# Cross-attention plus top-2 MoE block in raw Bass: software-pipelined token tiles, on-chip routing lists, and gather/scatter-add expert passes

A Trainium2 kernel in raw Bass, reviewed for correctness before it was run.

## The reference

~~~python
import numpy as np
import jax
import jax.numpy as jnp
def _softmax(x, axis=-1):
    return jax.nn.softmax(x, axis=axis)
def _gelu(x):
    return jax.nn.gelu(x, approximate=True)
def _silu(x):
    return jax.nn.silu(x)
def _sigmoid(x):
    return jax.nn.sigmoid(x)
def _layernorm(x, axis=-1, eps=1e-05):
    m = jnp.mean(x, axis=axis, keepdims=True)
    v = jnp.var(x, axis=axis, keepdims=True)
    return (x - m) / jnp.sqrt(v + eps)
def _scatter_add(tgt, idx, src, axis=0):
    return tgt.at[idx].add(src)
def _segment_sum(src, seg, n):
    return jax.ops.segment_sum(src, seg, n)
kernel_name = 'mk_xattn_ffn_d1_seqx_r4_84614f'
def setup_inputs(seed: int=0):
    np.random.seed(seed)
    _w = jnp.asarray
    def _rec_inputs():
        import jax
        import jax.numpy as jnp
        _rk = jax.random.key(seed)
        x = 7.22e-05 + 1 * jax.random.normal(jax.random.fold_in(_rk, 1), (8, 512, 512), jnp.float32)
        _lenS = 512 - jax.random.randint(jax.random.fold_in(_rk, 7), (8,), 0, max(1, 512 // 4) + 1, jnp.int32)
        _lenS2 = 64 - jax.random.randint(jax.random.fold_in(_rk, 8), (8,), 0, max(1, 64 // 4) + 1, jnp.int32)
        _ctx_512P = jax.random.normal(jax.random.fold_in(_rk, 11), (8, 16, 128), jnp.float32)
        _ctx_512c = jax.random.dirichlet(jax.random.fold_in(_rk, 511), 0.3 * jnp.ones((16,), jnp.float32), (8, 64))
        _ctx_512t = jnp.einsum('bsk,bkd->bsd', _ctx_512c, _ctx_512P)
        _ctx_512t = _ctx_512t * jax.lax.rsqrt(jnp.mean(jnp.square(_ctx_512t)) + 1e-12) * 0.953939
        ctx_512 = -0.000514642 + 1.00011 * (_ctx_512t + 0.3 * jax.random.normal(jax.random.fold_in(_rk, 611), (8, 64, 128), jnp.float32))
        return (x, ctx_512)
    x, ctx_512 = _rec_inputs()
    def _L0_xattn_setup():
        import jax, jax.numpy as jnp
        import numpy as np
        B, S, H, NH, L = (2, 512, 512, 16, 128)
        HD = H // NH
        key = jax.random.key(seed)
        k1, k2, k3, k4, k5 = jax.random.split(key, 5)
        scale = 0.02
        return {'q': jax.random.normal(k1, (B, S, H), dtype=jnp.float32), 'latent_kv': jax.random.normal(k2, (B, S, L), dtype=jnp.float32), 'Wq': jax.random.normal(k3, (H, H), dtype=jnp.float32) * scale, 'Wkv_expand': jax.random.normal(k4, (2 * H, L), dtype=jnp.float32) * scale, 'Wout': jax.random.normal(k5, (H, H), dtype=jnp.float32) * scale}
    _L0_xattn_all = _L0_xattn_setup()
    _L0_xattn_in = {k: v for k, v in _L0_xattn_all.items() if k in ('Wq', 'Wkv_expand', 'Wout')}
    del _L0_xattn_all
    def _L0_ffn_setup():
        import jax, jax.numpy as jnp
        import numpy as np
        H = 512
        E = 8
        K = 2
        I = 256
        NS = 1
        B, S = (2, 512)
        key = jax.random.key(seed)
        ks = jax.random.split(key, 12)
        std = 0.02
        return {'hidden_states': jax.random.normal(ks[0], (B, S, H), dtype=jnp.float32), 'router_w': jax.random.normal(ks[1], (E, H), dtype=jnp.float32) * std, 'wg': jax.random.normal(ks[2], (E, H, I), dtype=jnp.float32) * std, 'wu': jax.random.normal(ks[3], (E, H, I), dtype=jnp.float32) * std, 'wd': jax.random.normal(ks[4], (E, I, H), dtype=jnp.float32) * std, 'sg_w': jax.random.normal(ks[5], (H, I * NS), dtype=jnp.float32) * std, 'sg_b': jnp.zeros((I * NS,), dtype=jnp.float32), 'su_w': jax.random.normal(ks[6], (H, I * NS), dtype=jnp.float32) * std, 'su_b': jnp.zeros((I * NS,), dtype=jnp.float32), 'sd_w': jax.random.normal(ks[7], (I * NS, H), dtype=jnp.float32) * std, 'sd_b': jnp.zeros((H,), dtype=jnp.float32)}
    _L0_ffn_all = _L0_ffn_setup()
    _L0_ffn_in = {k: v for k, v in _L0_ffn_all.items() if k in ('router_w', 'wg', 'wu', 'wd', 'sg_w', 'sg_b', 'su_w', 'su_b', 'sd_w', 'sd_b')}
    del _L0_ffn_all
    return {'x': x, 'ctx_512': ctx_512, 'L0_xattn_Wq': _L0_xattn_in['Wq'], 'L0_xattn_Wkv_expand': _L0_xattn_in['Wkv_expand'], 'L0_xattn_Wout': _L0_xattn_in['Wout'], 'L0_ffn_router_w': _L0_ffn_in['router_w'], 'L0_ffn_wg': _L0_ffn_in['wg'], 'L0_ffn_wu': _L0_ffn_in['wu'], 'L0_ffn_wd': _L0_ffn_in['wd'], 'L0_ffn_sg_w': _L0_ffn_in['sg_w'], 'L0_ffn_sg_b': _L0_ffn_in['sg_b'], 'L0_ffn_su_w': _L0_ffn_in['su_w'], 'L0_ffn_su_b': _L0_ffn_in['su_b'], 'L0_ffn_sd_w': _L0_ffn_in['sd_w'], 'L0_ffn_sd_b': _L0_ffn_in['sd_b']}
def reference(x, ctx_512, L0_xattn_Wq, L0_xattn_Wkv_expand, L0_xattn_Wout, L0_ffn_router_w, L0_ffn_wg, L0_ffn_wu, L0_ffn_wd, L0_ffn_sg_w, L0_ffn_sg_b, L0_ffn_su_w, L0_ffn_su_b, L0_ffn_sd_w, L0_ffn_sd_b):
    import jax
    import jax.numpy as jnp
    def _L0_xattn_ref(q, latent_kv, Wq, Wkv_expand, Wout):
        import jax, jax.numpy as jnp
        import numpy as np
        B, S, H, NH, L = (2, 512, 512, 16, 128)
        HD = H // NH
        b, sq, _ = q.shape
        sk = latent_kv.shape[1]
        qp = q @ Wq.T
        kv = latent_kv @ Wkv_expand.T
        k, v = jnp.split(kv, 2, axis=-1)
        qh = qp.reshape(b, sq, NH, HD).transpose(0, 2, 1, 3)
        kh = k.reshape(b, sk, NH, HD).transpose(0, 2, 1, 3)
        vh = v.reshape(b, sk, NH, HD).transpose(0, 2, 1, 3)
        inv_sqrt_d = 1.0 / jnp.sqrt(jnp.float32(HD))
        scores = jnp.einsum('bhqd,bhkd->bhqk', qh, kh) * inv_sqrt_d
        causal = jnp.tril(jnp.ones((sq, sk), dtype=bool))
        scores = jnp.where(causal, scores, jnp.finfo(scores.dtype).min)
        attn = jax.nn.softmax(scores, axis=-1)
        out = jnp.einsum('bhqk,bhkd->bhqd', attn, vh)
        out = out.transpose(0, 2, 1, 3).reshape(b, sq, H)
        return out @ Wout.T
    def _L0_ffn_ref(hidden_states, router_w, wg, wu, wd, sg_w, sg_b, su_w, su_b, sd_w, sd_b):
        import jax, jax.numpy as jnp
        import numpy as np
        H = 512
        E = 8
        K = 2
        I = 256
        NS = 1
        B, S = (2, 512)
        x = hidden_states.reshape(-1, H)
        T = x.shape[0]
        logits = x @ router_w.T
        scores, top_idx = jax.lax.top_k(logits, K)
        comb = jnp.zeros((T, E), dtype=x.dtype).at[jnp.arange(T)[:, None], top_idx].set(scores)
        g = jnp.einsum('td,edi->eti', x, wg)
        u = jnp.einsum('td,edi->eti', x, wu)
        h = jax.nn.silu(g) * u
        y = jnp.einsum('eti,eid->etd', h, wd)
        moe_out = jnp.einsum('etd,te->td', y, comb)
        se = jax.nn.silu(x @ sg_w + sg_b) * (x @ su_w + su_b) @ sd_w + sd_b
        out = (moe_out + se).reshape(hidden_states.shape)
        return out
    x = x + _L0_xattn_ref(_layernorm(x, axis=-1), ctx_512, L0_xattn_Wq, L0_xattn_Wkv_expand, L0_xattn_Wout)
    x = x + _L0_ffn_ref(_layernorm(x, axis=-1), L0_ffn_router_w, L0_ffn_wg, L0_ffn_wu, L0_ffn_wd, L0_ffn_sg_w, L0_ffn_sg_b, L0_ffn_su_w, L0_ffn_su_b, L0_ffn_sd_w, L0_ffn_sd_b)
    return x
_drawn_inputs = setup_inputs
def setup_inputs(seed=0):
    import zlib
    import numpy as np
    out = dict(_drawn_inputs(seed))
    spreads = {'L0_ffn_sg_b': (0.0, 0.8), 'L0_ffn_su_b': (0.0, 0.8), 'L0_ffn_sd_b': (0.0, 0.1)}
    factors = {'L0_xattn_Wq': 23.894}
    for name, (base, spread) in spreads.items():
        noise = np.random.default_rng([zlib.crc32(name.encode()), seed]).standard_normal(out[name].shape)
        drawn = base * np.exp(spread * noise) if base else spread * noise
        out[name] = jnp.asarray(drawn.astype(out[name].dtype))
    for name, factor in factors.items():
        out[name] = (out[name] * factor).astype(out[name].dtype)
    return out
~~~

## The kernel

A first version; none has passed the check yet.

The kernel computes layernorm, causal cross-attention, a second layernorm, a shared gated FFN and a top-2 mixture of eight experts for 4096 tokens, all in fp32. Thirty-two token tiles run through a pipeline up to four tiles deep, spread over five engines and ordered by hand-written semaphores. Block-diagonal K and V tiles let one matmul serve several heads, and a ones column in V yields the softmax sums. One-hot matmuls then build per-expert token lists, and 72 expert slots gather normalized rows, run the selected expert and scatter-add weighted results into the output.

~~~python
import concourse.bass as bass
from concourse import mybir
from contextlib import ExitStack
F32 = mybir.dt.float32
I32 = mybir.dt.int32
U32 = mybir.dt.uint32
ALU = mybir.AluOpType
ACT = mybir.ActivationFunctionType
AX = mybir.AxisListType
P = 128
B, S, H = 8, 512, 512
NH, HD = 16, 32
SK, L = 64, 128
E, I = 8, 256
C = H // P
CI = I // P
PAIRS = NH // 2
HPC = P // HD
TPB = S // P
T = B * S // P
TOKENS = T * P
SLOTS = 2 * T + E
VW = HD + 1
EPS = 1e-5
BIG = 3.4e38
FAR = 8192.0
SCALE = float(HD) ** -0.5
AHEAD = 3
GU = C * 2 * I
WE = GU + CI * H
EARLY = 5
def xattn_moe(nc, x, ctxT, wqT, wkT, wvT, woT, routerT, experts, shared, sh_b, sd_b, out):
    xn_dram = nc.dram_tensor("normed_tokens", [TOKENS, H], F32, kind="Internal").ap()
    stack = ExitStack()
    with stack:
        def sb(name, shape, dt=F32):
            return stack.enter_context(nc.sbuf_tensor(name, shape, dt))
        def sem(name):
            return stack.enter_context(nc.semaphore(name))
        w_exp = sb("w_exp", [P, E, WE])
        w_sh = sb("w_sh", [P, WE])
        w_q = sb("w_q", [P, C, H])
        w_o = sb("w_o", [P, C, H])
        w_r = sb("w_r", [P, C, E])
        k_size = B * C * HPC * SK
        k_flat = w_exp[:, :, :].rearrange("p e w -> p (e w)")[:, E * WE - k_size:]
        k_bd = k_flat.rearrange("p (b c h k) -> p b c h k", b=B, c=C, h=HPC)
        v_bd = sb("v_bd", [P, B, PAIRS, 2, VW])
        ident = sb("ident", [P, P])
        sh_bias = sb("sh_bias", [P, 2 * I])
        sd_bias = sb("sd_bias", [P, H])
        mask = sb("mask", [P, SK])
        minus_half = sb("minus_half", [P, 1])
        ones_row = sb("ones_row", [1, P])
        x_in = sb("x_in", [P, 4, H])
        xn1 = sb("xn1", [P, H])
        xn1T = sb("xn1T", [P, C, P])
        qT = sb("qT", [P, C, P])
        probs = sb("probs", [P, NH, SK])
        probsT = sb("probsT", [P, PAIRS, P])
        attn = sb("attn", [P, NH, HD])
        attnT = sb("attnT", [P, C, P])
        x1 = sb("x1", [P, H])
        x1b = sb("x1b", [P, 2, H])
        xn2 = sb("xn2", [P, 2, H])
        xn2T = sb("xn2T", [P, C, P])
        gate_up = sb("gate_up", [P, 2 * I])
        tanh_g = sb("tanh_g", [P, I])
        hid = sb("hid", [P, I])
        hidT = sb("hidT", [P, CI, P])
        base = sb("base", [P, 2, H])
        stats = sb("stats", [P, 2, 6])
        moments = sb("moments", [P, 2, 2])
        rstd = sb("rstd", [P, 2, 2])
        recip = sb("recip", [P, NH])
        head_max = sb("head_max", [P, NH])
        logits = sb("logits", [P, T, E])
        gather_at = sb("gather_at", [P, SLOTS], U32)
        add_at = sb("add_at", [P, SLOTS], U32)
        weight_at = sb("weight_at", [P, SLOTS])
        expert_of = sb("expert_of", [1, SLOTS], I32)
        gather_now = sb("gather_now", [P, 4], U32)
        add_now = sb("add_now", [P, 2], U32)
        v_flat = v_bd[:, :, :, :, :].rearrange("p b r h w -> p (b r h w)")
        TE = T * E
        def scratch(n):
            return v_flat[:, n * TE:(n + 1) * TE]
        (eq, oneh1, oneh2, second, both, totals, ones_te, cum, before, rank_all, selected,
         steps128, rev) = [scratch(n) for n in range(13)]
        te = dict(t=T, e=E)
        small = sb("small", [P, 8 * T])
        picked = sb("picked", [P, 6, 2, T])
        picked_i = sb("picked_i", [P, 2, 2, T], I32)
        tri = xn1[:, 0:P]
        ones_pp = xn1[:, P:2 * P]
        iota_p = xn1[:, 2 * P:3 * P]
        iota_s = xn1[:, 3 * P:3 * P + SLOTS]
        token_no = small[:, 0:T]
        hot_lo = probs[:, :, :].rearrange("p h k -> p (h k)")[:, 0:4 * P].rearrange("p (n q) -> p n q", n=4)
        hot_hi = probsT[:, :, :].rearrange("p r q -> p (r q)")[:, 0:8 * SLOTS].rearrange(
            "p (n v s) -> p n v s", n=4, v=2)
        le_tab = x_in[0:1, :, :].rearrange("p a h -> p (a h)")[:, 0:SLOTS * E].rearrange("p (s e) -> p s e", e=E)
        y = base
        silu_g = tanh_g
        ctx_sb = x_in[:, 0:2, :].rearrange("p a h -> p (a h)").rearrange("p (b d k) -> p b d k", b=B, d=2)
        wk_sb = x_in[:, 2, :]
        wv_sb = x_in[:, 3, :]
        bias_rows = base[0:1, :, :]
        psum = stack.enter_context(nc.psum_tensor("psum", [P, 8, 512], F32))
        def bank(n, k=1):
            return psum[:, n:n + k, :].rearrange("p n w -> p (n w)")
        ctx_in = sem("ctx_in")
        waits_met = sem("waits_met")
        wq_in, wo_in, wsh_in, experts_in, experts_late_in = [sem(n) for n in (
            "wq_in", "wo_in", "wsh_in", "experts_in", "experts_late_in")]
        const_made, const_ready, kv_zeroed = sem("const_made"), sem("const_ready"), sem("kv_zeroed")
        k_mm, bias_mm, v_mm, bias_copied, kv_copied, v_copied = [sem(n) for n in (
            "k_mm", "bias_mm", "v_mm", "bias_copied", "kv_copied", "v_copied")]
        x_loaded = [sem(f"x_loaded{i}") for i in range(4)]
        ln1_chain, ln1_var, ln1_rstd, ln2_chain, ln2_var, ln2_rstd, ln1_eps, ln2_eps = [sem(n) for n in (
            "ln1_chain", "ln1_var", "ln1_rstd", "ln2_chain", "ln2_var", "ln2_rstd", "ln1_eps", "ln2_eps")]
        xn1_ready, xn1T_mm, xn1T_ready, q_mm, qT_ready = [sem(n) for n in (
            "xn1_ready", "xn1T_mm", "xn1T_ready", "q_mm", "qT_ready")]
        scores_mm, masked, max_ready, shifted, probs_ready = [sem(n) for n in (
            "scores_mm", "masked", "max_ready", "shifted", "probs_ready")]
        probsT_mm, probsT_ready, av_mm, recip_ready, attn_ready = [sem(n) for n in (
            "probsT_mm", "probsT_ready", "av_mm", "recip_ready", "attn_ready")]
        attnT_mm, attnT_ready, proj_mm, x1_ready, x1b_ready = [sem(n) for n in (
            "attnT_mm", "attnT_ready", "proj_mm", "x1_ready", "x1b_ready")]
        xn2_ready, xn2T_mm, xn2T_ready, gu_mm, gu_ready, tanh_ready = [sem(n) for n in (
            "xn2_ready", "xn2T_mm", "xn2T_ready", "gu_mm", "gu_ready", "tanh_ready")]
        hid_chain, hid_ready, hidT_mm, hidT_ready, down_mm, base_ready = [sem(n) for n in (
            "hid_chain", "hid_ready", "hidT_mm", "hidT_ready", "down_mm", "base_ready")]
        xn2_stored = [sem(f"xn2_stored{i}") for i in range(2)]
        base_stored = [sem(f"base_stored{i}") for i in range(2)]
        route_const, route_chain, both_ready, rank_mm = [sem(n) for n in (
            "route_const", "route_chain", "both_ready", "rank_mm")]
        hot_ready, hot_used, list_ready = [sem(n) for n in (
            "hot_ready", "hot_used", "list_ready")]
        gather_set, add_set = sem("gather_set"), sem("add_set")
        gathered = [sem(f"gathered{i}") for i in range(4)]
        xg_mm, xgT_ready, egu_mm, silu_ready, ehid_ready, ehidT_mm, ehidT_ready, edown_mm, y_ready, y_added = [
            sem(n) for n in ("xg_mm", "xgT_ready", "egu_mm", "silu_ready", "ehid_ready", "ehidT_mm",
                             "ehidT_ready", "edown_mm", "y_ready", "y_added")]
        def live(tile):
            return not isinstance(tile, int) or 0 <= tile < T
        def wait(eng, semaphore, value):
            if not isinstance(value, int) or value > 0:
                eng.wait_ge(semaphore, value)
        def plain(eng):
            eng.sem_inc(waits_met, 1)
        def over_tiles(eng, step, behind):
            for b in range(2):
                for j in range(TPB):
                    step(b, j)
            with eng.Fori(2, B) as b:
                for j in range(TPB):
                    step(b, j)
            for j in range(behind):
                step(B, j)
        def elive(tile):
            return not isinstance(tile, int) or 0 <= tile < SLOTS
        def over_list(eng, step, behind):
            for j in range(4):
                step(0, j)
            with eng.Fori(1, SLOTS // 4) as q:
                for j in range(4):
                    step(q, j)
            for j in range(behind):
                step(SLOTS // 4, j)
        block = stack.enter_context(nc.Block())
        @block.sync
        def _(sp):
            sp.dma_start(ctx_sb[:, :, 0, :], ctxT).then_inc(ctx_in, 16)
            sp.dma_start(ctx_sb[:, :, 1, :], ctxT).then_inc(ctx_in, 16)
            sp.dma_start(wk_sb, wkT).then_inc(ctx_in, 16)
            sp.dma_start(wv_sb, wvT).then_inc(ctx_in, 16)
            sp.dma_start(bias_rows[:, 0, :], sh_b).then_inc(ctx_in, 16)
            sp.dma_start(bias_rows[:, 1, :], sd_b).then_inc(ctx_in, 16)
            sp.dma_start(w_q[:, :, :], wqT).then_inc(wq_in, 16)
            sp.dma_start(w_r[:, :, :], routerT).then_inc(wq_in, 16)
            sp.wait_ge(v_mm, B)
            def step(b, j):
                tile = TPB * b + j
                wait(sp, x1_ready, tile - 3)
                sp.dma_start(x_in[:, j, :], x[bass.ds(tile * P, P), :]).then_inc(x_loaded[j], 16)
            def weights(b, j):
                if b == 0 and j == 1:
                    sp.dma_start(w_o[:, :, :], woT).then_inc(wo_in, 16)
                    sp.dma_start(w_sh[:, :], shared).then_inc(wsh_in, 16)
                if b == 1 and j == 0:
                    for e in range(EARLY):
                        sp.dma_start(w_exp[:, e, :], experts[:, e, :]).then_inc(experts_in, 16)
            for b in range(2):
                for j in range(TPB):
                    step(b, j)
                    weights(b, j)
            with sp.Fori(2, B) as b:
                for j in range(TPB):
                    step(b, j)
            sp.wait_ge(scores_mm, T)
            for e in range(EARLY, E):
                sp.dma_start(w_exp[:, e, :], experts[:, e, :]).then_inc(experts_late_in, 16)
        @block.gpsimd
        def _(pool):
            pool.memset(ident[:, :], 0.0).then_inc(const_made, 1)
            pool.memset(mask[:, :], BIG).then_inc(const_made, 1)
            pool.memset(minus_half[:, :], -0.5).then_inc(const_made, 1)
            pool.memset(ones_row[:, :], 1.0).then_inc(const_ready, 1)
            pool.wait_ge(const_made, 3)
            pool.affine_select(out=ident[:, :], in_=ident[:, :], compare_op=ALU.not_equal, fill=1.0, base=0,
                               pattern=[[-1, P]], channel_multiplier=1).then_inc(const_ready, 1)
            pool.affine_select(out=mask[:, :], in_=mask[:, :], compare_op=ALU.is_ge, fill=-BIG, base=0,
                               pattern=[[-1, SK]], channel_multiplier=1).then_inc(const_ready, 1)
            pool.memset(k_flat, 0.0).then_inc(kv_zeroed, 1)
            def inv_std(which, tile, var, eps_added, out_sem):
                pool.wait_ge(var, tile + 1)
                plain(pool)
                pool.tensor_scalar(rstd[:, which, 0:1], moments[:, which, 1:2], EPS, None, ALU.add).then_inc(eps_added, 1)
                pool.wait_ge(eps_added, tile + 1)
                pool.tensor_tensor(rstd[:, which, 1:2], rstd[:, which, 0:1], minus_half[:, :],
                                   ALU.pow).then_inc(out_sem, 1)
            pool.wait_ge(bias_copied, 2)
            def step(b, j):
                tile = TPB * b + j
                t3 = tile - 3
                if live(t3):
                    inv_std(1, t3, ln2_var, ln2_eps, ln2_rstd)
                if live(tile):
                    inv_std(0, tile, ln1_var, ln1_eps, ln1_rstd)
                if live(t3):
                    pool.wait_ge(x1_ready, t3 + 1)
                    wait(pool, base_ready, t3 - 1)
                    pool.tensor_tensor(x1b[:, (j - 3) % 2, :], x1[:, :], sd_bias[:, :], ALU.add).then_inc(x1b_ready, 1)
            over_tiles(pool, step, 3)
            pool.wait_ge(av_mm, T)
            pool.wait_ge(xn1T_mm, T)
            pool.memset(tri, 1.0).then_inc(route_const, 1)
            pool.memset(ones_pp, 1.0).then_inc(route_const, 1)
            pool.wait_ge(route_const, 1)
            pool.affine_select(out=tri, in_=tri, compare_op=ALU.is_ge, fill=0.0, base=-1,
                               pattern=[[1, P]], channel_multiplier=-1).then_inc(route_const, 1)
            pool.iota(iota_p, pattern=[[1, P]], base=0, channel_multiplier=0,
                      allow_small_or_imprecise_dtypes=True).then_inc(route_const, 1)
            pool.iota(iota_s, pattern=[[1, SLOTS]], base=0, channel_multiplier=0,
                      allow_small_or_imprecise_dtypes=True).then_inc(route_const, 1)
            pool.iota(token_no, pattern=[[P, T]], base=1, channel_multiplier=1,
                      allow_small_or_imprecise_dtypes=True).then_inc(route_const, 1)
            pool.iota(rev.rearrange("p (t e) -> p t e", **te), pattern=[[0, T], [-1, E]], base=E, channel_multiplier=0,
                      allow_small_or_imprecise_dtypes=True).then_inc(route_const, 1)
            pool.iota(steps128.rearrange("p (e t) -> p e t", **te), pattern=[[0, E], [P, T]], base=0,
                      channel_multiplier=0, allow_small_or_imprecise_dtypes=True).then_inc(route_const, 1)
            pool.wait_ge(list_ready, 1)
            for i in range(2):
                pool.wait_ge(xn2_stored[i], 16 * T // 2)
                pool.wait_ge(base_stored[i], 16 * T // 2)
            def gather(tile, ring):
                wait(pool, xg_mm, tile - 3)
                pool.tensor_copy(gather_now[:, ring:ring + 1], gather_at[:, bass.ds(tile, 1)]).then_inc(gather_set, 1)
                pool.wait_ge(gather_set, tile + 1)
                plain(pool)
                pool.indirect_dma_start(x_in[:, ring, :], None, xn_dram,
                                        bass.IndirectOffsetOnAxis(gather_now[:, ring:ring + 1], 0)).then_inc(gathered[ring], 16)
            def add(tile, ring):
                pool.tensor_copy(add_now[:, ring:ring + 1], add_at[:, bass.ds(tile, 1)]).then_inc(add_set, 1)
                pool.wait_ge(add_set, tile + 1)
                pool.wait_ge(y_ready, tile + 1)
                wait(pool, y_added, 16 * tile)
                plain(pool)
                pool.indirect_dma_start(out, bass.IndirectOffsetOnAxis(add_now[:, ring:ring + 1], 0),
                                        y[:, ring, :], None, bounds_check=TOKENS - 1, oob_is_err=False,
                                        compute_op=ALU.add).then_inc(y_added, 16)
            for t in range(8):
                gather(t, t % 4)
                if t >= 6:
                    add(t - 6, t % 2)
            with pool.Fori(2, SLOTS // 4) as q:
                for j in range(4):
                    gather(4 * q + j, j)
                    add(4 * q + (j - 6), j % 2)
            for t in range(SLOTS, SLOTS + 6):
                add(t - 6, t % 2)
            pool.wait_ge(y_added, 16 * SLOTS)
        @block.scalar
        def _(act):
            act.wait_ge(bias_mm, 2)
            act.activation(sh_bias[:, :], bank(4), ACT.Copy).then_inc(bias_copied, 1)
            act.activation(sd_bias[:, :], bank(5), ACT.Copy).then_inc(bias_copied, 1)
            def step(b, j):
                tile = TPB * b + j
                t2, t3, t4 = tile - 2, tile - 3, tile - 4
                if live(t2):
                    act.wait_ge(probsT_mm, t2 + 1)
                    act.activation(probsT[:, :, :], bank(2, 2), ACT.Copy).then_inc(probsT_ready, 1)
                if live(t3):
                    act.wait_ge(xn2T_mm, t3 + 1)
                    act.activation(xn2T[:, :, :], bank(4), ACT.Copy).then_inc(xn2T_ready, 1)
                    act.wait_ge(xn2_ready, t3 + 1)
                    act.dma_start(xn_dram[bass.ds(t3 * P, P), :], xn2[:, (j - 3) % 2, :]
                                  ).then_inc(xn2_stored[(j - 3) % 2], 16)
                if live(tile):
                    act.wait_ge(xn1T_mm, tile + 1)
                    act.activation(xn1T[:, :, :], bank(5), ACT.Copy).then_inc(xn1T_ready, 1)
                if live(tile - 1):
                    act.wait_ge(shifted, tile)
                    act.activation(probs[:, :, :], probs[:, :, :], ACT.Exp, scale=SCALE).then_inc(probs_ready, 1)
                if live(t4):
                    act.wait_ge(base_ready, t4 + 1)
                    act.dma_start(out[bass.ds(t4 * P, P), :], base[:, j % 2, :]).then_inc(base_stored[j % 2], 16)
                if live(t3):
                    act.wait_ge(gu_ready, t3 + 1)
                    act.activation(tanh_g[:, :], gate_up[:, 0:I], ACT.Tanh, scale=0.5).then_inc(tanh_ready, 1)
                if live(t2):
                    act.wait_ge(attnT_mm, t2 + 1)
                    act.activation(attnT[:, :, :], bank(6), ACT.Copy).then_inc(attnT_ready, 1)
                if live(tile):
                    act.wait_ge(q_mm, tile + 1)
                    act.activation(qT[:, :, :], bank(7), ACT.Copy).then_inc(qT_ready, 1)
                if live(t3):
                    act.wait_ge(hidT_mm, t3 + 1)
                    act.activation(hidT[:, :, :], psum[:, 3, 0:I], ACT.Copy).then_inc(hidT_ready, 1)
                    act.activation(logits[:, bass.ds(t3, 1), :], psum[:, 3, I:I + E], ACT.Copy).then_inc(hidT_ready, 1)
            over_tiles(act, step, 4)
            def estep(q, j):
                t = 4 * q + j
                if elive(t - 1):
                    act.wait_ge(egu_mm, t)
                    act.activation(silu_g[:, :], psum[:, 1, 0:I], ACT.Silu).then_inc(silu_ready, 1)
                if elive(t):
                    act.wait_ge(xg_mm, t + 1)
                    act.activation(xn2T[:, :, :], bank(0), ACT.Copy).then_inc(xgT_ready, 1)
                if elive(t - 1):
                    act.wait_ge(ehidT_mm, t)
                    act.activation(hidT[:, :, :], psum[:, 2, 0:I], ACT.Copy).then_inc(ehidT_ready, 1)
            over_list(act, estep, 1)
        @block.vector
        def _(dve):
            dve.memset(v_bd[:, :, :, :, :], 0.0).then_inc(kv_zeroed, 1)
            dve.wait_ge(kv_zeroed, 2)
            dve.memset(v_bd[0:SK, :, :, 0, HD:VW], 1.0).then_inc(kv_copied, 1)
            dve.memset(v_bd[SK:P, :, :, 1, HD:VW], 1.0).then_inc(kv_copied, 1)
            dve.wait_ge(k_mm, 1)
            for c in range(C):
                for h in range(HPC):
                    rows = slice(HD * h, HD * h + HD)
                    dve.tensor_copy(k_bd[rows, :, c, h, :],
                                    psum[rows, c, :].rearrange("p (b k) -> p b k", b=B)).then_inc(kv_copied, 1)
            for b in range(B):
                dve.wait_ge(v_mm, b + 1)
                for h in range(2):
                    rows = slice(SK * h, SK * h + SK)
                    dve.tensor_copy(v_bd[rows, b, :, h, 0:HD], psum[rows, 6 + b % 2, :].rearrange(
                        "p (r h d) -> p r h d", h=2, d=HD)[:, :, h, :]).then_inc(v_copied, 1)
            def stage_stats(which, src, chain, var, tile):
                dve.bn_stats(stats[:, which, :], src).then_inc(chain, 1)
                dve.wait_ge(chain, tile + 1)
                plain(dve)
                dve.bn_aggr(moments[:, which, :], stats[:, which, :]).then_inc(var, 1)
            def step(b, j):
                tile = TPB * b + j
                t1, t2, t3, t4 = tile - 1, tile - 2, tile - 3, tile - 4
                if live(t3):
                    dve.wait_ge(proj_mm, t3 + 1)
                    wait(dve, x1b_ready, t3)
                    dve.tensor_tensor(x1[:, :], bank(2), x_in[:, (j - 3) % 4, :], ALU.add).then_inc(x1_ready, 1)
                    dve.wait_ge(x1_ready, t3 + 1)
                    stage_stats(1, x1[:, :], ln2_chain, ln2_var, t3)
                if live(tile):
                    dve.wait_ge(x_loaded[j], 16 * (b + 1))
                    stage_stats(0, x_in[:, j, :], ln1_chain, ln1_var, tile)
                if live(t3):
                    uses = (TPB // 2) * b + (j - 3) // 2
                    wait(dve, xn2_stored[(j - 3) % 2], 16 * uses)
                    dve.wait_ge(ln2_rstd, t3 + 1)
                    dve.tensor_scalar(xn2[:, (j - 3) % 2, :], x1[:, :], moments[:, 1, 0:1], rstd[:, 1, 1:2],
                                      ALU.subtract, ALU.mult).then_inc(xn2_ready, 1)
                if live(tile):
                    dve.wait_ge(ln1_rstd, tile + 1)
                    wait(dve, xn1T_mm, tile)
                    dve.tensor_scalar(xn1[:, :], x_in[:, j, :], moments[:, 0, 0:1], rstd[:, 0, 1:2],
                                      ALU.subtract, ALU.mult).then_inc(xn1_ready, 1)
                if live(t4):
                    dve.wait_ge(down_mm, t4 + 1)
                    dve.wait_ge(x1b_ready, t4 + 1)
                    uses = (TPB // 2) * (b - 1) + j // 2
                    wait(dve, base_stored[j % 2], 16 * uses)
                    dve.tensor_tensor(base[:, j % 2, :], bank(5), x1b[:, j % 2, :], ALU.add).then_inc(base_ready, 1)
                if live(t1):
                    dve.wait_ge(scores_mm, t1 + 1)
                    wait(dve, probsT_mm, t1)
                    scores = bank(0, 2).rearrange("p (h k) -> p h k", k=SK)
                    if (j - 1) % TPB == 0:
                        dve.tensor_tensor(probs[:, :, :], scores, mask[:, None, :].to_broadcast([P, NH, SK]),
                                          ALU.min).then_inc(masked, 1)
                        dve.wait_ge(masked, b + 1)
                        scores = probs[:, :, :]
                    dve.tensor_reduce(head_max[:, :], scores, AX.X, ALU.max).then_inc(max_ready, 1)
                    dve.wait_ge(max_ready, t1 + 1)
                    dve.tensor_tensor(probs[:, :, :], scores, head_max[:, :, None].to_broadcast([P, NH, SK]),
                                      ALU.subtract).then_inc(shifted, 1)
                if live(t2):
                    dve.wait_ge(av_mm, t2 + 1)
                    av = psum[:, 6:8, 0:4 * 2 * VW].rearrange("p n (q w) -> p n q w", w=VW)
                    dve.reciprocal(recip[:, :].rearrange("p (n q) -> p n q", n=2), av[:, :, :, HD]).then_inc(recip_ready, 1)
                    dve.wait_ge(recip_ready, t2 + 1)
                    wait(dve, attnT_mm, t2)
                    dve.tensor_tensor(attn[:, :, :].rearrange("p (n q) d -> p n q d", n=2), av[:, :, :, 0:HD],
                                      recip[:, :].rearrange("p (n q) -> p n q", n=2)[:, :, :, None].to_broadcast(
                                          [P, 2, NH // 2, HD]), ALU.mult).then_inc(attn_ready, 1)
                if live(t3):
                    dve.wait_ge(gu_mm, t3 + 1)
                    dve.tensor_tensor(gate_up[:, :], bank(4), sh_bias[:, :], ALU.add).then_inc(gu_ready, 1)
                    dve.wait_ge(tanh_ready, t3 + 1)
                    dve.scalar_tensor_tensor(tanh_g[:, :], tanh_g[:, :], 1.0, gate_up[:, 0:I],
                                             ALU.add, ALU.mult).then_inc(hid_chain, 1)
                    dve.wait_ge(hid_chain, t3 + 1)
                    wait(dve, hidT_mm, t3)
                    dve.scalar_tensor_tensor(hid[:, :], tanh_g[:, :], 0.5, gate_up[:, I:2 * I],
                                             ALU.mult, ALU.mult).then_inc(hid_ready, 1)
            dve.wait_ge(bias_copied, 2)
            dve.wait_ge(const_ready, 3)
            over_tiles(dve, step, 4)
            links = [0]
            def link(ins):
                links[0] += 1
                ins.then_inc(route_chain, 1)
                dve.wait_ge(route_chain, links[0])
            def by_te(a):
                return a.rearrange("p (t e) -> p t e", **te)
            def by_et(a):
                return a.rearrange("p (e t) -> p e t", **te)
            def over_e(a):
                return a[:, :, None].to_broadcast([P, T, E])
            dve.wait_ge(hidT_ready, 2 * T)
            dve.wait_ge(route_const, 8)
            lg = logits[:, :, :]
            best = picked[:, 0, :, :]
            top = small[:, 2 * T:3 * T]
            def pick(values, k, oneh):
                link(dve.tensor_reduce(best[:, k, :], values, AX.X, ALU.max))
                link(dve.tensor_tensor(by_te(eq), values, over_e(best[:, k, :]), ALU.is_equal))
                link(dve.tensor_tensor(eq, eq, rev, ALU.mult))
                link(dve.tensor_reduce(top, by_te(eq), AX.X, ALU.max))
                link(dve.tensor_tensor(by_te(oneh), by_te(eq), over_e(top), ALU.is_equal))
            pick(lg, 0, oneh1)
            link(dve.scalar_tensor_tensor(second, oneh1, -BIG, logits[:, :, :].rearrange("p t e -> p (t e)"),
                                          ALU.mult, ALU.add))
            pick(by_te(second), 1, oneh2)
            dve.tensor_tensor(both, oneh1, oneh2, ALU.add).then_inc(both_ready, 1)
            link(dve.memset(ones_te, 1.0))
            link(dve.memset(by_et(ones_te)[:, :, 0:1], 0.0))
            dve.wait_ge(rank_mm, 1)
            rank = psum[:, 0, 0:TE]
            link(dve.tensor_copy(by_et(totals), by_te(psum[:, 0, TE:2 * TE]).rearrange("p t e -> p e t")))
            link(dve.tensor_tensor_scan(cum, ones_te, totals, 0.0, ALU.mult, ALU.add))
            link(dve.tensor_tensor(before, cum, totals, ALU.subtract))
            link(dve.tensor_tensor(by_te(rank_all), by_te(rank), by_et(before).rearrange("p e t -> p t e"), ALU.add))
            n_tiles, t_cum, t_before, ones_e = [small[:, 3 * T + 8 * n:3 * T + 8 * n + E] for n in range(4)]
            link(dve.tensor_tensor(by_et(eq), by_et(cum)[:, :, T - 1:T].to_broadcast([P, E, T]), by_et(steps128), ALU.is_gt))
            link(dve.tensor_reduce(n_tiles, by_et(eq), AX.X, ALU.add))
            link(dve.memset(ones_e, 1.0))
            link(dve.tensor_tensor_scan(t_cum, ones_e, n_tiles, 0.0, ALU.mult, ALU.add))
            link(dve.tensor_tensor(t_before, t_cum, n_tiles, ALU.subtract))
            link(dve.tensor_tensor(le_tab, t_cum[0:1, None, :].to_broadcast([1, SLOTS, E]),
                                   iota_s[0:1, :, None].to_broadcast([1, SLOTS, E]), ALU.is_le))
            exp_f = small[0:1, 4 * T:4 * T + SLOTS]
            link(dve.tensor_reduce(exp_f, le_tab, AX.X, ALU.add))
            link(dve.tensor_scalar(expert_of[:, :], exp_f, float(E - 1), None, ALU.min))
            within, first, lo, hi = [picked[:, n, :, :] for n in (1, 2, 3, 4)]
            for k, oneh in enumerate((oneh1, oneh2)):
                link(dve.tensor_tensor(selected, oneh, rank_all, ALU.mult))
                link(dve.tensor_reduce(within[:, k, :], by_te(selected), AX.X, ALU.add))
                link(dve.tensor_tensor(by_te(selected), by_te(oneh), t_before[:, None, :].to_broadcast([P, T, E]), ALU.mult))
                link(dve.tensor_reduce(first[:, k, :], by_te(selected), AX.X, ALU.add))
            link(dve.tensor_copy(picked_i[:, 0, :, :], within))
            link(dve.tensor_scalar(picked_i[:, 1, :, :], picked_i[:, 0, :, :], P - 1, None, ALU.bitwise_and))
            link(dve.tensor_copy(lo, picked_i[:, 1, :, :]))
            link(dve.tensor_scalar(picked_i[:, 1, :, :], picked_i[:, 0, :, :], 7, None, ALU.arith_shift_right))
            link(dve.tensor_copy(hi, picked_i[:, 1, :, :]))
            link(dve.tensor_tensor(hi, hi, first, ALU.add))
            def hot(t, k, n):
                col = bass.ds(t, 1)
                dve.tensor_scalar(hot_lo[:, n, :], iota_p, lo[:, k, col], None, ALU.is_equal)
                dve.tensor_scalar(hot_hi[:, n, 0, :], iota_s, hi[:, k, col], token_no[:, col], ALU.is_equal, ALU.mult)
                dve.tensor_scalar(hot_hi[:, n, 1, :], iota_s, hi[:, k, col], best[:, k, col],
                                  ALU.is_equal, ALU.mult).then_inc(hot_ready, 1)
            for t in range(2):
                for k in range(2):
                    hot(t, k, 2 * t + k)
            with dve.Fori(1, T // 2) as pair:
                for i in range(2):
                    for k in range(2):
                        dve.wait_ge(hot_used, 4 * pair + (2 * i + k - 3))
                        hot(2 * pair + i, k, 2 * i + k)
            dve.wait_ge(hot_used, 2 * T)
            token1 = psum[:, 1, 0:SLOTS]
            fl = [hid[:, n * SLOTS:(n + 1) * SLOTS] for n in range(3)]
            link(dve.tensor_copy(weight_at[:, :], psum[:, 1, SLOTS:2 * SLOTS]))
            link(dve.tensor_scalar(fl[0], token1, 1.0, 0.0, ALU.subtract, ALU.max))
            link(dve.tensor_copy(gather_at[:, :], fl[0]))
            link(dve.tensor_scalar(fl[1], token1, 0.0, FAR, ALU.is_equal, ALU.mult))
            link(dve.tensor_tensor(fl[2], fl[1], fl[0], ALU.add))
            dve.tensor_copy(add_at[:, :], fl[2]).then_inc(list_ready, 1)
            def estep(q, j):
                t = 4 * q + j
                if elive(t - 1):
                    dve.wait_ge(silu_ready, t)
                    wait(dve, ehidT_mm, t - 1)
                    dve.tensor_tensor(hid[:, :], psum[:, 1, I:2 * I], silu_g[:, :], ALU.mult).then_inc(ehid_ready, 1)
                if elive(t - 2):
                    dve.wait_ge(edown_mm, t - 1)
                    wait(dve, y_added, 16 * (t - 3))
                    dve.tensor_scalar(y[:, j % 2, :], bank(3), weight_at[:, bass.ds(t - 2, 1)], None,
                                      ALU.mult).then_inc(y_ready, 1)
            dve.wait_ge(list_ready, 1)
            for i in range(2):
                dve.wait_ge(base_stored[i], 16 * T // 2)
            over_list(dve, estep, 2)
        @block.tensor
        def _(pe):
            pe.wait_ge(ctx_in, 6 * 16)
            pe.wait_ge(const_ready, 3)
            for c in range(C):
                last = pe.matmul(psum[:, c, :].rearrange("p (b k) -> p b k", b=B), wk_sb[:, c * P:(c + 1) * P],
                                 ctx_sb[:, :, 0, :], start=True, stop=True)
            last.then_inc(k_mm, 1)
            for n in range(2):
                pe.matmul(bank(4 + n), ones_row[:, :], bias_rows[:, n, :], start=True, stop=True).then_inc(bias_mm, 1)
            for b in range(B):
                wait(pe, v_copied, 2 * (b - 1))
                pe.matmul(bank(6 + b % 2), ctx_sb[:, b, :, :].rearrange("p d k -> p (d k)"), wv_sb,
                          start=True, stop=True).then_inc(v_mm, 1)
            def transposes(dst, src, n, done):
                for c in range(n):
                    last = pe.transpose(dst[:, c * P:(c + 1) * P], src[:, c * P:(c + 1) * P], ident[:, :])
                last.then_inc(done, 1)
            def product(dst, lhsT, rhs, n, done):
                for c in range(n):
                    last = pe.matmul(dst, lhsT[:, c, :], rhs[c], start=(c == 0), stop=(c == n - 1))
                if done is not None:
                    last.then_inc(done, 1)
            w_gu = [w_sh[:, c * 2 * I:(c + 1) * 2 * I] for c in range(C)]
            w_down = [w_sh[:, GU + c * H:GU + (c + 1) * H] for c in range(CI)]
            def step(b, j):
                tile = TPB * b + j
                t1, t2, t3 = tile - 1, tile - 2, tile - 3
                if live(t2):
                    pe.wait_ge(probs_ready, t2 + 1)
                    wait(pe, x1_ready, t3 + 1)
                    wait(pe, hidT_ready, 2 * (t3))
                    transposes(bank(2, 2), probs[:, :, :].rearrange("p h k -> p (h k)"), PAIRS, probsT_mm)
                if live(t1):
                    pe.wait_ge(qT_ready, t1 + 1)
                    wait(pe, shifted, t1)
                    if isinstance(t1, int) and t1 == 0:
                        pe.wait_ge(kv_copied, 2 + C * HPC)
                    batch = b + (j - 1) // TPB
                    for c in range(C):
                        last = pe.matmul(psum[:, c // 2, (c % 2) * 2 * P:(c % 2) * 2 * P + 2 * P], qT[:, c, :],
                                         k_bd[:, bass.ds(batch, 1), c, :, :].rearrange("p o h k -> p (o h k)"),
                                         start=True, stop=True)
                    last.then_inc(scores_mm, 1)
                if live(t3):
                    pe.wait_ge(xn2_ready, t3 + 1)
                    wait(pe, gu_ready, t3)
                    transposes(bank(4), xn2[:, (j - 3) % 2, :], C, xn2T_mm)
                if live(t2):
                    pe.wait_ge(probsT_ready, t2 + 1)
                    wait(pe, attnT_ready, t2)
                    wait(pe, qT_ready, t1 + 1 if live(t1) else T)
                    if isinstance(t2, int) and t2 == 0:
                        pe.wait_ge(v_copied, 2 * B)
                    batch = b + (j - 2) // TPB
                    for r in range(PAIRS):
                        col = (r % 4) * 2 * VW
                        last = pe.matmul(psum[:, 6 + r // 4, col:col + 2 * VW], probsT[:, r, :],
                                         v_bd[:, bass.ds(batch, 1), r, :, :].rearrange("p o h w -> p (o h w)"),
                                         start=True, stop=True)
                    last.then_inc(av_mm, 1)
                if live(tile):
                    pe.wait_ge(xn1_ready, tile + 1)
                    wait(pe, base_ready, tile - 3)
                    transposes(bank(5), xn1[:, :], C, xn1T_mm)
                if live(t3):
                    pe.wait_ge(xn2T_ready, t3 + 1)
                    if isinstance(t3, int) and t3 == 0:
                        pe.wait_ge(wsh_in, 16)
                    product(bank(4), xn2T, w_gu, C, gu_mm)
                if live(t2):
                    pe.wait_ge(attn_ready, t2 + 1)
                    transposes(bank(6), attn[:, :, :].rearrange("p h d -> p (h d)"), C, attnT_mm)
                if live(tile):
                    pe.wait_ge(xn1T_ready, tile + 1)
                    if isinstance(tile, int) and tile == 0:
                        pe.wait_ge(wq_in, 2 * 16)
                    for o in range(C):
                        for c in range(C):
                            last = pe.matmul(psum[:, 7, o * P:(o + 1) * P], w_q[:, c, o * P:(o + 1) * P],
                                             xn1T[:, c, :], start=(c == 0), stop=(c == C - 1))
                    last.then_inc(q_mm, 1)
                if live(t3):
                    pe.wait_ge(hid_ready, t3 + 1)
                    wait(pe, probsT_ready, t2 + 1 if live(t2) else T)
                    product(psum[:, 3, I:I + E], xn2T, [w_r[:, c, :] for c in range(C)], C, None)
                    transposes(psum[:, 3, :], hid, CI, hidT_mm)
                if live(t2):
                    pe.wait_ge(attnT_ready, t2 + 1)
                    if isinstance(t2, int) and t2 == 0:
                        pe.wait_ge(wo_in, 16)
                    product(bank(2), attnT, [w_o[:, c, :] for c in range(C)], C, proj_mm)
                if live(t3):
                    pe.wait_ge(hidT_ready, 2 * t3 + 1)
                    wait(pe, xn1T_ready, tile + 1 if live(tile) else T)
                    product(bank(5), hidT, w_down, CI, down_mm)
            over_tiles(pe, step, 3)
            pe.wait_ge(both_ready, 1)
            pe.wait_ge(route_const, 3)
            pe.wait_ge(shifted, T)
            pe.matmul(psum[:, 0, 0:TE], tri, both, start=True, stop=True)
            pe.matmul(psum[:, 0, TE:2 * TE], ones_pp, both, start=True, stop=True).then_inc(rank_mm, 1)
            def place(t, k, n, **flags):
                pe.wait_ge(hot_ready, 2 * t + k + 1)
                return pe.matmul(psum[:, 1, 0:2 * SLOTS], hot_lo[:, n, :],
                                 hot_hi[:, n, :, :].rearrange("p v s -> p (v s)"), **flags).then_inc(hot_used, 1)
            for t in range(2):
                for k in range(2):
                    place(t, k, 2 * t + k, start=(t + k == 0), stop=False)
            with pe.Fori(1, T // 2 - 1) as pair:
                for i in range(2):
                    for k in range(2):
                        place(2 * pair + i, k, 2 * i + k, start=False, stop=False)
            for i in range(2):
                for k in range(2):
                    place(T - 2 + i, k, 2 * i + k, start=False, stop=(i + k == 2))
            def expert_weights(e, at, width):
                return w_exp[:, bass.ds(e, 1), at:at + width].rearrange("p o w -> p (o w)")
            def estep(q, j):
                t = 4 * q + j
                if elive(t - 1):
                    pe.wait_ge(xgT_ready, t)
                    wait(pe, ehid_ready, t - 1)
                    plain(pe)
                    e = pe.value_load(expert_of[0:1, bass.ds(t - 1, 1)], min_val=0, max_val=E - 1)
                    product(bank(1), xn2T, [expert_weights(e, c * 2 * I, 2 * I) for c in range(C)], C, egu_mm)
                if elive(t):
                    pe.wait_ge(gathered[j], 16 * (q + 1))
                    wait(pe, xgT_ready, t)
                    transposes(bank(0), x_in[:, j, :], C, xg_mm)
                if elive(t - 2):
                    pe.wait_ge(ehidT_ready, t - 1)
                    wait(pe, y_ready, t - 2)
                    plain(pe)
                    e = pe.value_load(expert_of[0:1, bass.ds(t - 2, 1)], min_val=0, max_val=E - 1)
                    product(bank(3), hidT, [expert_weights(e, GU + c * H, H) for c in range(CI)], CI, edown_mm)
                if elive(t - 1):
                    pe.wait_ge(ehid_ready, t)
                    wait(pe, ehidT_ready, t - 1)
                    transposes(bank(2), hid, CI, ehidT_mm)
            pe.wait_ge(list_ready, 1)
            pe.wait_ge(experts_in, EARLY * 16)
            pe.wait_ge(experts_late_in, (E - EARLY) * 16)
            over_list(pe, estep, 2)
def kernel(**inputs):
    import numpy as np
    import concourse.bacc as bacc
    from concourse.bass_utils import run_bass_kernel_spmd as run
    a = {n: np.asarray(v) for n, v in inputs.items()}
    def rows(w):
        return w.reshape(-1, P, w.shape[-1]).transpose(1, 0, 2)
    def ffn(wg, wu, wd):
        gu = np.concatenate([rows(wg), rows(wu)], axis=2)
        return np.concatenate([gu.reshape(P, -1), rows(wd).reshape(P, -1)], axis=1)
    wg, wu, wd = (a["L0_ffn_" + n] for n in ("wg", "wu", "wd"))
    wkv = a["L0_xattn_Wkv_expand"]
    arrays = {
        "x": a["x"].reshape(TOKENS, H),
        "ctxT": a["ctx_512"].transpose(2, 0, 1),
        "wqT": rows(a["L0_xattn_Wq"].T),
        "wkT": wkv[:H].T,
        "wvT": wkv[H:].T,
        "woT": rows(a["L0_xattn_Wout"].T),
        "routerT": rows(a["L0_ffn_router_w"].T),
        "experts": np.stack([ffn(wg[e], wu[e], wd[e]) for e in range(E)], axis=1),
        "shared": ffn(a["L0_ffn_sg_w"], a["L0_ffn_su_w"], a["L0_ffn_sd_w"]),
        "sh_b": np.concatenate([a["L0_ffn_sg_b"], a["L0_ffn_su_b"]]).reshape(1, 2 * I),
        "sd_b": a["L0_ffn_sd_b"].reshape(1, H),
    }
    arrays = {n: np.ascontiguousarray(v) for n, v in arrays.items()}
    nc = bacc.Bacc("TRN2", target_bir_lowering=False, num_devices=1)
    args = [nc.dram_tensor(n, v.shape, mybir.dt.from_np(v.dtype), kind="ExternalInput").ap() for n, v in arrays.items()]
    out = nc.dram_tensor("out", [TOKENS, H], F32, kind="ExternalOutput").ap()
    xattn_moe(nc, *args, out)
    r = run(nc, [arrays], core_ids=[0])
    return r.results[0]["out"].reshape(B, S, H)
~~~

## The check

The check is the build for the chip, then a run in the instruction-level simulator with its race detector on. The run must end, and the outputs must be finite and agree with the reference within bounds. The ways it can end:

A. it passes
B. a data race: two accesses to the same memory (SBUF, PSUM or DRAM) that nothing orders, a PSUM bank conflict among them
C. a semaphore race: a wait that different increments can meet, or an increment or clear that is not ordered with a wait and can change what the wait sees
D. deadlock or hang: instructions wait on each other for ever, whether the build finds the cycle, the simulator stops, or the run times out
E. NaN or inf turns up in an output or on the way
F. wrong values: finite, but they differ from the reference by more than the check allows
G. a read of memory that was never written or still holds another tile's data, or an access out of bounds
H. the build refuses the kernel: no space, an operand or instruction that the hardware rules do not allow, or a check of the builder such as low-precision accumulation
I. the chip stops the program with an error

## The review, before the run

**Buffers that hold two things.** K lives in the last 8192 of 24576 columns of `w_exp`, from column 16384. The five early experts end at 15360, so they miss it. The late ones follow `sp.wait_ge(scores_mm, T)`. `x_in` first holds context and K/V weights, and SP reloads it only after `sp.wait_ge(v_mm, B)`. Routing scratch in `v_bd` (13·256 = 3328 of 4224) follows `pool.wait_ge(av_mm, T)`, which reaches DVE through `route_const` 8. `tri` and the iotas in `xn1` follow `xn1T_mm` T. `hot_lo`/`hot_hi` overlay `probs`/`probsT` after DVE has met `av_mm` 32. `le_tab` in `x_in` precedes `list_ready`, and the gathers come after it.

**PSUM, tile phase.**
- Banks 0-1: new scores wait `shifted` t1.
- Banks 2-3: `probsT` transposes wait `x1_ready` t3+1 and `hidT_ready` 2·t3, which is both ACT reads of tile-4. Logits and `hid` transposes wait `probsT_ready`.
- Bank 4: waits `gu_ready`, then `xn2T_ready`.
- Bank 5: waits `base_ready` tile-3, then `xn1T_ready`.
- Banks 6-7: AV waits `attnT_ready` t2 and `qT_ready` t1+1. Q follows `attn_ready` in PE order.

No bank is left open to two engines at once.

**Rings.** `xn2` uses 2b+(j-3)//2 = floor(t3/2), correct for j=0..3. The store is issued after ACT meets `xn2T_mm`, so `xn2_stored` also covers PE's read. `base` uses 2(b-1)+j//2, correct. `x1b` waits `base_ready` t3-1. `x_in` waits `x1_ready` tile-3.

**Cycles.** Within one step, the order on PE, ACT, DVE and Pool depends only on earlier items of that step or of earlier steps. SP's tile 4 needs x1(0). That needs `w_o`, queued at (0,1). The drain trips (3, 4, 4, 3) finish t3=31 on PE and Pool, and t4=31 on ACT and DVE.

**Routing.** `tri[p,i]` is 1 for p<i, giving an exclusive rank. The zero at t=0 in `ones_te` resets the scan per expert. At most 71 tiles are needed for 72 slots. PE places 4+14·4+4 = 64 one-hots, matching `hot_used` 2T. Only the first sets `start`, and nothing else starts a group in bank 1. Token numbers up to 4096 are exact in fp32. Empty positions get index 8192 and are dropped by `bounds_check`. Indices that land are unique within a slot.

**Expert phase.** A gather waits `xg_mm` tile-3. `y` waits 16·(t-3) of `y_added`. Adds are serial through `16 * tile`, so `add_now` is free two tiles later. Pool's last add is tile 71. The initial `out` rows are covered by `base_stored` 256 on each ring.

**Semaphores.** DMAs that share `ctx_in`, `wq_in`, `experts_in` or `experts_late_in` are waited for in full (96, 32, 80, 48). `kv_zeroed` has two writers and is waited at 2. `waits_met` has no waiter. `pool.wait_ge(route_const, 1)` follows two Pool increments, and tri's comes first in order. `hot_ready` rides on the third of three DVE writes. Both rest on in-order completion within one engine, and the Trainium skill's PSUM page calls these queues strict FIFO.

**Space and operands.** SBUF comes to about 203,000 bytes per partition. The Trainium skill's SBUF page gives about 208 KiB usable, so it fits. DVE takes at most one PSUM input. The attention multiply needs three free dimensions.

**Numerics.** -3.4e38 minus a small maximum stays finite, and its exp is 0. Only j=0 tiles need the mask, since later queries exceed all 64 keys. Ties pick the lowest expert through `rev`. Raw logits are the weights, as in the reference. Every PSUM range read is fully written.

**Least trust.** Builder acceptance: `ALU.pow` in a Pool `tensor_tensor`, ACT copies whose output is 3-D and input 2-D, and register-valued waits, which only some instructions shield with `plain`. The code alone cannot close these. After that comes the phase change, where several buffers change meaning.

A 0.63, B 0.10, C 0.04, D 0.04, E 0.02, F 0.05, G 0.03, H 0.08, I 0.01

Forecast: A

## The result

The version passed the check.

## Why

The pass is one result for the whole kernel. No earlier version and no run with a part left out is shown. What follows is read from the code, and each slip named is not run.

**K inside the expert weights.** `k_flat` takes 8192 columns of `w_exp`, from 16384 to the end at 24576. Each expert takes 3072, so `EARLY = 5` ends at 15360. Expert 5 would run to 18432, across K, and it is loaded only after `sp.wait_ge(scores_mm, T)`. With `EARLY = 6`, nothing would keep that load from writing over K while score matmuls still need it.

**Banks with several users.** Bank 3 holds half of `probsT`, then logits and `hidT`, and bank 2 also takes the output projection. The next transposes wait `x1_ready` at t3+1 and `hidT_ready` at 2·t3. ACT increments `hidT_ready` twice per tile, so 2·t3 covers both reads of tile-4, the last user of bank 3. A wait on t3 alone would be met far too early.

**Rings.** The `xn2` store count `(TPB // 2) * b + (j - 3) // 2` equals floor(t3/2), the number of earlier stores on that ring. The `base` count does the same for t4. One less would let DVE write into a tile whose store is still in flight.

**Phase change.** Pool writes `xn1` and the scratch in `v_bd` only after `av_mm` and `xn1T_mm` reach T. DVE reaches its scratch work through `dve.wait_ge(route_const, 8)`, which counts Pool's eight writes. Gathers follow `list_ready`, so `le_tab` in `x_in` is finished. Both ring semaphores of `xn2_stored` must reach 256 before a row is gathered, and both of `base_stored` before a row is added to.

**Lists.** The 8192 assignments fill 64 tiles, and eight partial ends add at most seven, so 71 of 72 slots can be needed. Exactly 64 one-hot matmuls run and only the first sets `start`. A second `start` in bank 1 would have turned the sum into an overwrite. Empty positions carry token 0 and weight 0, gather row 0, and scatter to 8192, which `bounds_check=TOKENS - 1` drops.

**Scatter-add.** A slot serves one expert and a token's two experts differ, so no row of `out` repeats within a slot; only the dropped index 8192 can. Between slots, `wait(pool, y_added, 16 * tile)` lets one add finish before the next starts. Without it, two read-modify-writes of one row could overlap.

**Expert pipeline.** One `xn2T` buffer is enough because PE reads it for t-1 before it issues the transposes for t, and ACT overwrites it only after `xg_mm` reaches t+1. `hidT` is protected in the same way.

**Numerics.** Subtracting the row maximum keeps `Exp` at or below one. Masked entries of about -3.4e38 stay finite.

The operands the review doubted, such as `ALU.pow` on Pool and register-valued waits, were accepted by the build. The evidence does not settle which waits are needed and which are redundant, how wide the numerical margin is, or what each `plain` call is for. `waits_met` has no waiter, so its role cannot be read from the code.

## On a chip

The pass leaves open how close `Exp`, `Tanh` and `Silu` come on silicon: the Trainium skill's "ScalarE: Activation LUTs" says results follow per-function error budgets and are not fp32-exact, and an error upstream of the router could change a near-tied top-2 choice. Whether `ALU.pow` on Pool and the indirect accumulate with dropped rows behave on a chip as in the simulator rests on nothing shown.

## The review in hindsight

The forecast was right. The steps that decided it were counts worked with real numbers: K starting at column 16384 against early experts ending at 15360, `hidT_ready` at 2·t3 as two reads per tile, 71 of 72 slots, and 64 one-hots against `hot_used`. The space sum of about 203,000 bytes closed another doubt.

Two parts were thinner than their tone. The PSUM list stops at the tile phase, and the expert phase gets no bank-by-bank account. The code closes it: bank 0 waits `xgT_ready`, bank 1 `ehid_ready`, bank 2 `ehidT_ready` and bank 3 `y_ready`. ACT and DVE both read bank 1, but DVE waits `silu_ready` first. The single `xn2T`, `hidT` and `hid` buffers of that phase are not discussed either.

"Every PSUM range read is fully written" is stated without its sums. For the attention output, four pairs of 66 columns give the 264 that are read.

Naming builder acceptance as the least-trusted place was fair, since the code could not settle it.

## What to carry to other kernels

When a buffer changes meaning between phases, write down the column ranges of both uses and find, for every engine or DMA that touches the old use, the wait that orders it before the new one. When a semaphore is incremented more than once per trip, check that every waiter multiplies by the same number. Accumulating DMAs need unique rows within one transfer and a completion wait between transfers that may touch the same row.
